# Later start of the FFN down-projection schedule and a larger ring of SiLU buffers

A Trainium2 kernel in raw Bass, reviewed for correctness before it was run.

## The reference

~~~python
import numpy as np
import jax
import jax.numpy as jnp
def _softmax(x, axis=-1):
    return jax.nn.softmax(x, axis=axis)
def _gelu(x):
    return jax.nn.gelu(x, approximate=True)
def _silu(x):
    return jax.nn.silu(x)
def _sigmoid(x):
    return jax.nn.sigmoid(x)
def _layernorm(x, axis=-1, eps=1e-05):
    m = jnp.mean(x, axis=axis, keepdims=True)
    v = jnp.var(x, axis=axis, keepdims=True)
    return (x - m) / jnp.sqrt(v + eps)
def _scatter_add(tgt, idx, src, axis=0):
    return tgt.at[idx].add(src)
def _segment_sum(src, seg, n):
    return jax.ops.segment_sum(src, seg, n)
kernel_name = 'mk_seq_postln_d1_jaxref_r8_3568e0'
def setup_inputs(seed: int=0):
    np.random.seed(seed)
    _w = jnp.asarray
    def _L0_attn_setup():
        import jax, jax.numpy as jnp
        import numpy as np
        D_MODEL = 128
        N_HEADS = 16
        D_K = D_MODEL // N_HEADS
        MAX_POS = 64
        ATT_SPAN = MAX_POS
        B, T = (4, 128)
        SCALE_FACTOR = 3
        def _heads(y):
            b, t, _ = y.shape
            return y.reshape(b, t, N_HEADS, D_K).transpose(0, 2, 1, 3)
        key = jax.random.key(seed)
        ks = jax.random.split(key, 16)
        init = lambda k, shape: jax.random.normal(k, shape, dtype=jnp.float32) * 0.02
        inp = {'x': jax.random.normal(ks[0], (B, T, D_MODEL), dtype=jnp.float32), 'Wq': init(ks[1], (D_MODEL, D_MODEL)), 'bq': jnp.zeros((D_MODEL,), jnp.float32), 'Wk': init(ks[2], (D_MODEL, D_MODEL)), 'bk': jnp.zeros((D_MODEL,), jnp.float32), 'Wv': init(ks[3], (D_MODEL, D_MODEL)), 'bv': jnp.zeros((D_MODEL,), jnp.float32), 'Wo': init(ks[4], (D_MODEL, D_MODEL)), 'bo': jnp.zeros((D_MODEL,), jnp.float32), 'Wpk': init(ks[5], (D_MODEL, D_MODEL)), 'bpk': jnp.zeros((D_MODEL,), jnp.float32), 'Wpq': init(ks[6], (D_MODEL, D_MODEL)), 'bpq': jnp.zeros((D_MODEL,), jnp.float32), 'rel_emb': init(ks[7], (2 * ATT_SPAN, D_MODEL))}
        return inp
    _L0_attn_in = _L0_attn_setup()
    def _L0_ffn_setup():
        import jax, jax.numpy as jnp
        import numpy as np
        DIM = 128
        HID = 256
        OUT = 128
        NE = 8
        TOPK = 2
        def _xavier(key, shape):
            fan_in, fan_out = (shape[-2], shape[-1])
            lim = jnp.sqrt(6.0 / (fan_in + fan_out))
            return jax.random.uniform(key, shape, jnp.float32, -lim, lim)
        key = jax.random.key(seed)
        ks = jax.random.split(key, 8)
        X = jax.random.normal(ks[0], (4, 128, DIM), jnp.float32)
        W1 = _xavier(ks[1], (NE, DIM, HID))
        W3 = _xavier(ks[2], (NE, DIM, HID))
        W2 = _xavier(ks[3], (NE, HID, OUT))
        b1 = jnp.zeros((NE, HID), jnp.float32)
        b3 = jnp.zeros((NE, HID), jnp.float32)
        b2 = jnp.zeros((NE, OUT), jnp.float32)
        Wg = _xavier(ks[4], (DIM, NE))
        bg = jnp.zeros((NE,), jnp.float32)
        Wf = _xavier(ks[5], (OUT, OUT))
        bf = jnp.zeros((OUT,), jnp.float32)
        return {'X': X, 'W1': W1, 'b1': b1, 'W3': W3, 'b3': b3, 'W2': W2, 'b2': b2, 'Wg': Wg, 'bg': bg, 'Wf': Wf, 'bf': bf}
    _L0_ffn_in = _L0_ffn_setup()
    _d = {'L0_attn_x': _L0_attn_in['x'], 'L0_attn_Wq': _L0_attn_in['Wq'], 'L0_attn_bq': _L0_attn_in['bq'], 'L0_attn_Wk': _L0_attn_in['Wk'], 'L0_attn_bk': _L0_attn_in['bk'], 'L0_attn_Wv': _L0_attn_in['Wv'], 'L0_attn_bv': _L0_attn_in['bv'], 'L0_attn_Wo': _L0_attn_in['Wo'], 'L0_attn_bo': _L0_attn_in['bo'], 'L0_attn_Wpk': _L0_attn_in['Wpk'], 'L0_attn_bpk': _L0_attn_in['bpk'], 'L0_attn_Wpq': _L0_attn_in['Wpq'], 'L0_attn_bpq': _L0_attn_in['bpq'], 'L0_attn_rel_emb': _L0_attn_in['rel_emb'], 'L0_ffn_W1': _L0_ffn_in['W1'], 'L0_ffn_b1': _L0_ffn_in['b1'], 'L0_ffn_W3': _L0_ffn_in['W3'], 'L0_ffn_b3': _L0_ffn_in['b3'], 'L0_ffn_W2': _L0_ffn_in['W2'], 'L0_ffn_b2': _L0_ffn_in['b2'], 'L0_ffn_Wg': _L0_ffn_in['Wg'], 'L0_ffn_bg': _L0_ffn_in['bg'], 'L0_ffn_Wf': _L0_ffn_in['Wf'], 'L0_ffn_bf': _L0_ffn_in['bf']}
    _x0 = _d['L0_attn_x']
    _d['L0_attn_x'] = jax.random.normal(jax.random.fold_in(jax.random.key(seed), 1), (2, 1024, 128), dtype=_x0.dtype)
    del _x0
    return _d
def reference(L0_attn_x, L0_attn_Wq, L0_attn_bq, L0_attn_Wk, L0_attn_bk, L0_attn_Wv, L0_attn_bv, L0_attn_Wo, L0_attn_bo, L0_attn_Wpk, L0_attn_bpk, L0_attn_Wpq, L0_attn_bpq, L0_attn_rel_emb, L0_ffn_W1, L0_ffn_b1, L0_ffn_W3, L0_ffn_b3, L0_ffn_W2, L0_ffn_b2, L0_ffn_Wg, L0_ffn_bg, L0_ffn_Wf, L0_ffn_bf):
    def _L0_attn_ref(x, Wq, bq, Wk, bk, Wv, bv, Wo, bo, Wpk, bpk, Wpq, bpq, rel_emb):
        import jax, jax.numpy as jnp
        import numpy as np
        D_MODEL = 128
        N_HEADS = 16
        D_K = D_MODEL // N_HEADS
        MAX_POS = 64
        ATT_SPAN = MAX_POS
        B, T = (4, 128)
        SCALE_FACTOR = 3
        def _heads(y):
            b, t, _ = y.shape
            return y.reshape(b, t, N_HEADS, D_K).transpose(0, 2, 1, 3)
        b, t, c = x.shape
        scale = 1.0 / jnp.sqrt(jnp.asarray(D_K * SCALE_FACTOR, x.dtype))
        Q = _heads(x @ Wq.T + bq)
        K = _heads(x @ Wk.T + bk)
        V = _heads(x @ Wv.T + bv)
        rel = jnp.arange(t)[None, :] - jnp.arange(t)[:, None]
        rel_pos = jnp.clip(rel + ATT_SPAN, 0, 2 * ATT_SPAN - 1)
        p2c_pos = jnp.clip(-rel + ATT_SPAN, 0, 2 * ATT_SPAN - 1)
        scores = jnp.einsum('bhqd,bhkd->bhqk', Q, K) * scale
        pos_key = (rel_emb @ Wpk.T + bpk).reshape(2 * ATT_SPAN, N_HEADS, D_K)
        c2p = jnp.einsum('bhqd,shd->bhqs', Q, pos_key) * scale
        c2p = jnp.take_along_axis(c2p, rel_pos[None, None, :, :], axis=-1)
        pos_query = (rel_emb @ Wpq.T + bpq).reshape(2 * ATT_SPAN, N_HEADS, D_K)
        p2c = jnp.einsum('bhkd,shd->bhks', K, pos_query) * scale
        p2c = jnp.take_along_axis(p2c, p2c_pos[None, None, :, :], axis=-1)
        p2c = jnp.swapaxes(p2c, -1, -2)
        scores = scores + c2p + p2c
        probs = jax.nn.softmax(scores, axis=-1)
        ctx = jnp.einsum('bhqk,bhkd->bhqd', probs, V)
        ctx = ctx.transpose(0, 2, 1, 3).reshape(b, t, c)
        return ctx @ Wo.T + bo
    def _L0_ffn_ref(X, W1, b1, W3, b3, W2, b2, Wg, bg, Wf, bf):
        import jax, jax.numpy as jnp
        import numpy as np
        DIM = 128
        HID = 256
        OUT = 128
        NE = 8
        TOPK = 2
        def _xavier(key, shape):
            fan_in, fan_out = (shape[-2], shape[-1])
            lim = jnp.sqrt(6.0 / (fan_in + fan_out))
            return jax.random.uniform(key, shape, jnp.float32, -lim, lim)
        gating = jax.nn.softmax(X @ Wg + bg, axis=-1)
        top_k_indices = jnp.argsort(gating, axis=-1)[..., -TOPK:]
        h1 = jnp.einsum('bsd,edh->bseh', X, W1) + b1
        h3 = jnp.einsum('bsd,edh->bseh', X, W3) + b3
        h = jax.nn.silu(h1 * h3)
        expert_outputs = jnp.einsum('bseh,eho->bseo', h, W2) + b2
        topk_out = jnp.take_along_axis(expert_outputs, top_k_indices[..., None], axis=2)
        topk_w = jnp.take_along_axis(gating, top_k_indices, axis=-1)
        mixed = jnp.sum(topk_w[..., None] * topk_out, axis=2)
        return mixed @ Wf + bf
    x = L0_attn_x
    x = _layernorm(x + _L0_attn_ref(x, L0_attn_Wq, L0_attn_bq, L0_attn_Wk, L0_attn_bk, L0_attn_Wv, L0_attn_bv, L0_attn_Wo, L0_attn_bo, L0_attn_Wpk, L0_attn_bpk, L0_attn_Wpq, L0_attn_bpq, L0_attn_rel_emb), axis=-1)
    x = _layernorm(x + _L0_ffn_ref(x, L0_ffn_W1, L0_ffn_b1, L0_ffn_W3, L0_ffn_b3, L0_ffn_W2, L0_ffn_b2, L0_ffn_Wg, L0_ffn_bg, L0_ffn_Wf, L0_ffn_bf), axis=-1)
    return x
_drawn_inputs = setup_inputs
def setup_inputs(seed=0):
    import zlib
    import numpy as np
    out = dict(_drawn_inputs(seed))
    spreads = {'L0_attn_bq': (0.0, 0.8),
     'L0_attn_bk': (0.0, 0.8),
     'L0_attn_bv': (0.0, 0.1),
     'L0_attn_bo': (0.0, 0.1),
     'L0_attn_bpk': (0.0, 0.8),
     'L0_attn_bpq': (0.0, 0.8),
     'L0_ffn_b1': (0.0, 0.273),
     'L0_ffn_b3': (0.0, 0.277),
     'L0_ffn_b2': (0.0, 0.1),
     'L0_ffn_bg': (0.0, 0.1),
     'L0_ffn_bf': (0.0, 0.1)}
    factors = {'L0_attn_Wq': 8.0,
     'L0_attn_Wk': 8.0,
     'L0_attn_Wv': 8.0,
     'L0_attn_Wpk': 8.0,
     'L0_attn_Wpq': 8.0,
     'L0_attn_rel_emb': 8.0}
    for name, (base, spread) in spreads.items():
        noise = np.random.default_rng([zlib.crc32(name.encode()), seed]).standard_normal(out[name].shape)
        drawn = base * np.exp(spread * noise) if base else spread * noise
        out[name] = jnp.asarray(drawn.astype(out[name].dtype))
    for name, factor in factors.items():
        out[name] = (out[name] * factor).astype(out[name].dtype)
    return out
~~~

## The kernel before

This version passed the check below.

Parts that the change does not touch are left out, as marked.

~~~python
import concourse.bass as bass
from concourse import mybir
from contextlib import ExitStack
F32 = mybir.dt.float32
BF16 = mybir.dt.bfloat16
ALU = mybir.AluOpType
ACT = mybir.ActivationFunctionType
AX_X = mybir.AxisListType.X
B, T, D = 2, 1024, 128
H, DK = 16, 8
P = 128
NT = T // P
UNITS = B * H
S = 128
HALF = S // 2
ROWS = 48
NEAR = 3 * P
QH = 512
SCALE = 1.0 / 24.0 ** 0.5
LOW = -3.0e38
NE, HID = 8, 256
EPS = 1e-5
B_L, A_L, B_R, A_R, BASE_ROWS, M_ROW, T_ROWS = 48, 51, 54, 57, 60, 64, 66
Q_ORDER, K_ORDER = (0, 0, 0, 1, 1, 2), (0, 1, 2, 0, 1, 0)
SLOTS_BEFORE, SLOTS_AFTER = 2, 2
# ... lines 26 to 34 left out
def prologue(nc, a, scr, keep):
    ctx = ExitStack()
    with ctx:
        def sb(name, shape, dt=F32):
            return ctx.enter_context(nc.sbuf_tensor(name, shape, dt))
        def sem(name):
            return ctx.enter_context(nc.semaphore(name))
# ... lines 42 to 64 left out
        ps = [ctx.enter_context(nc.psum_tensor(f"pp{i}", [P, QH], F32)) for i in range(8)]
# ... lines 66 to 76 left out
        CHUNKS = [(0, 0), (1, 0), (2, 0), (0, 1), (1, 1), (2, 1)]
        zrow = sb("zrow", [6, T], BF16)
        STEPS = 4 + 2 + 4 + 4 + 1 + 4 + 4
# ... lines 80 to 305 left out
def attention(nc, a, scr, keep):
    ctx = ExitStack()
    with ctx:
        def sb(name, shape, dt=F32):
            return ctx.enter_context(nc.sbuf_tensor(name, shape, dt))
        def sem(name):
            return ctx.enter_context(nc.semaphore(name))
# ... lines 313 to 329 left out
        nat = [ctx.enter_context(nc.psum_tensor(f"nat{i}", [P, T], F32)) for i in range(2)]
        tps = [ctx.enter_context(nc.psum_tensor(f"tps{i}", [P, QH], F32)) for i in range(2)]
        pv = ctx.enter_context(nc.psum_tensor("pv", [P, QH], F32))
        misc = ctx.enter_context(nc.psum_tensor("misc", [P, QH], F32))
# ... lines 334 to 348 left out
        LOADS = 3 + 3 + 2 + 2
        RAW_LOADS = 6
        def near_cols(t):
            return max(0, (t - 1) * P), min(T, (t + 2) * P)
        def far_pieces(t):
            lo, hi = near_cols(t)
            return [(i + 1, c0, c1) for i, (c0, c1) in enumerate(((0, lo), (hi, T))) if c1 > c0]
        FAR = [sum(len(far_pieces(t)) for t in range(n)) for n in range(NT + 1)]
# ... lines 357 to 363 left out
        PV_AT = {5: (1, 0), 7: (1, 1), 1: (2, 2), 3: (2, 3)}
        FIN_AT = 4
        MT_AT = 1
        RAW_AT = {2: 0, 3: 1, 5: 2, 6: 3}
        SUB_AT = {0: (0, 1), 1: (2, 3), 2: (4, 5), 3: (6, 7)}
        block = ctx.enter_context(nc.Block())
        @block.sync
        def _(sp):
            def load_parts(name, u, order, dsts, done):
# ... lines 373 to 377 left out
                else:
                    for r0, parts in ((0, 3), (24, 2), (40, 1)):
                        src = [[T, parts * DK], [1, T]]
                        if len(dsts[0].shape) == 3:
                            src = [[T, parts * DK], [0, 2], [1, T]]
                        sp.dma_start(dsts[0][r0:r0 + 8 * parts], bass.AP(scr[name], u * 3 * DK * T, src)).then_inc(done, 16)
# ... lines 384 to 445 left out
        def _(pe):
            pe.wait_ge(zeroed, 4)
            def natural(u, t):
# ... lines 449 to 459 left out
                for side, c0, c1 in ((0, 0, edge), (1, edge, T)):
                    for b0 in (0, QH):
                        l, r = max(c0, b0), min(c1, b0 + QH)
                        if r > l:
                            jobs.append((b0, l, lambda st_, l=l, r=r, side=side: nc.tensor.matmul(
                                o[:, l:r], q[0:BASE_ROWS, t * P:(t + 1) * P], k[0:BASE_ROWS, side, l:r],
                                start=st_, stop=False, skip_group_check=True)))
                for kt, p1, x0 in ((t - 1, P, 2 * P), (t, P, P), (t + 1, HALF, 0)):
                    if 0 <= kt < NT:
                        c = kt * P
                        jobs.append((c // QH * QH, c, lambda st_, kt=kt, p1=p1, x0=x0, c=c: nc.tensor.matmul(
                            o[:, c:c + p1], pk[0:p1, kt, x0:x0 + P], ident[0:p1, 0:p1],
                            start=False, stop=True, is_transpose=True, skip_group_check=True)))
# ... lines 473 to 477 left out
            def transposed(u, n):
# ... lines 479 to 484 left out
                G = near[u % 2]
                h0, h1 = half * QH, (half + 1) * QH
                first, last = True, None
                n0, n1 = max(h0, (kt - 1) * P), min(h1, kt * P + P + HALF)
                for side, c0, c1 in ((1, h0, min(h1, (kt - 1) * P)), (0, max(h0, kt * P + P + HALF), h1)):
                    if c1 > c0:
                        last = nc.tensor.matmul(o[:, c0 - h0:c1 - h0], k[0:T_ROWS, side, kt * P:(kt + 1) * P],
# ... lines 492 to 582 left out
                            act.wait_ge(finT_done, u - 1)
                        nc.scalar.activation(pvs[u % 2][:], pv[:], ACT.Copy).then_inc(pv_copied, 1)
                    if t in RAW_AT and unit(s + 2):
                        u, r = s + 2, RAW_AT[t]
                        kind, half = r // 2, r % 2
                        act.wait_ge(raw_done, 4 * u + r + 1)
                        if u >= 2:
                            act.wait_ge(skew_out[kind], 16 * (u - 1))
                        nc.scalar.activation(raw[u % 2][:, kind, 4 * half:4 * half + 4, :].rearrange("p t s -> p (t s)"),
                                             misc[:], ACT.Copy).then_inc(raw_copied, 1)
        @block.vector
        def _(v):
            v.wait_ge(zeroed, 4)
            nc.vector.memset(st[:], LOW).then_inc(m_step, 1)
            v.wait_ge(m_step, 1)
            steps = [1]
            def m_wait(ins):
                steps[0] += 1
                ins.then_inc(m_step, 1)
                v.wait_ge(m_step, steps[0])
            def finish(u):
                v.wait_ge(finT_done, u + 1)
                nc.vector.tensor_reduce(csum[:].rearrange("p (h t) n -> p h t n", h=2),
                                        misc[:].rearrange("p (t r h n) -> p h t n r", t=4, r=2, h=2)[:, :, :, 0:DK + 1, :],
                                        AX_X, ALU.add).then_inc(fin_step, 1)
                v.wait_ge(fin_step, 2 * u + 1)
                nc.vector.reciprocal(crec[:], csum[:, :, DK]).then_inc(fin_step, 1)
                v.wait_ge(fin_step, 2 * u + 2)
                b, h = u // H, u % H
                nc.vector.tensor_tensor(keep["ctx"][:, b * NT:(b + 1) * NT, h * DK:(h + 1) * DK],
                                        csum[:, :, 0:DK], crec[:].unsqueeze(2).to_broadcast([P, NT, DK]),
                                        ALU.mult).then_inc(fin_done, 1)
            for s in slots():
                for t in range(NT):
                    if unit(s):
                        u = s
                        v.wait_ge(nat_done, NT * u + t + 1)
                        if t in (0, NT // 2) and u >= 2:
                            v.wait_ge(t_done, 16 * (u - 2) + (10 if t == 0 else 16))
                        if t == 0 and u >= 1:
                            v.wait_ge(m_step, steps[0])
                        lo, hi = near_cols(t)
                        x0 = lo - (t - 1) * P
                        x1 = x0 + hi - lo
                        nc.vector.tensor_tensor_reduce(out=near[u % 2][:, t, x0:x1], in0=nat[t % 2][:, lo:hi],
                                                       in1=skew[u % 2][:, 0, t, x0:x1], scale=1.0, scalar=LOW,
                                                       op0=ALU.add, op1=ALU.max,
                                                       accum_out=st[:, t, 0:1]).then_inc(near_done, 1)
                        for piece, c0, c1 in far_pieces(t):
                            nc.vector.reduce_max(st[:, t, piece:piece + 1], nat[t % 2][:, c0:c1], AX_X)\
                                .then_inc(far_done, 1)
                    if t == FIN_AT and unit(s - 2):
                        finish(s - 2)
                    if t in SUB_AT and unit(s - 1):
                        u = s - 1
                        if t == 0:
                            v.wait_ge(m_hat_done, u + 1)
                        for i in SUB_AT[t]:
                            lo, hi = near_cols(i)
                            g = near[u % 2][:, i, lo - (i - 1) * P:hi - (i - 1) * P]
                            nc.vector.tensor_scalar(g, g, m_hat[:, i:i + 1], None, ALU.add).then_inc(sub_done, 1)
                if unit(s):
                    v.wait_ge(near_done, NT * (s + 1))
                    v.wait_ge(far_done, FAR[NT] * (s + 1))
                    m_wait(nc.vector.tensor_reduce(mx[:], st[:], AX_X, ALU.max))
                    if s >= 1:
                        v.wait_ge(mT_done, s)
                        v.wait_ge(m_done, s)
                    m_wait(nc.vector.tensor_scalar(mparts[:, :, 0], mx[:], -1.0, None, ALU.mult))
                    nc.vector.scalar_tensor_tensor(out=mparts[:, :, 1], in0=mx[:], scalar=-1.0, in1=mparts[:, :, 0],
                                                   op0=ALU.mult, op1=ALU.subtract).then_inc(m_done, 1)
                    v.wait_ge(m_done, s + 1)
                    nc.vector.tensor_tensor(m_hat[:], mparts[:, :, 0], mparts[:, :, 1], ALU.add).then_inc(m_hat_done, 1)
def ffn(nc, a, keep, out):
    ctx = ExitStack()
    NTOK = B * NT
    GROUPS = NTOK // 4
    GATE = 5
    HS = GATE + 7
    with ctx:
        def sb(name, shape, dt=F32):
            return ctx.enter_context(nc.sbuf_tensor(name, shape, dt))
        def sem(name):
            return ctx.enter_context(nc.semaphore(name))
        ident = keep["ident"]
        w1 = sb("w1", [P, NE, HID])
        w3 = sb("w3", [P, NE, HID])
        w2 = sb("w2", [P, NE, 2, D])
        b1 = sb("b1", [P, NE, 2])
        b3 = sb("b3", [P, NE, 2])
        wg = sb("wg", [P, NE])
        bg = sb("bg", [P, NE])
        wf = sb("wf", [P, D])
        bf = sb("bf", [P, D])
        b2rep = sb("b2rep", [P, D])
        tile_mask = sb("tile_mask", [P, NTOK])
        later = sb("later", [P, NE, NE])
        b2diag = sb("b2diag", [P, NTOK, D])
        xT = sb("xT2", [P, NTOK, P])
        y = sb("y", [P, NTOK, D])
        x1 = sb("x1", [P, NTOK, D])
        stats = sb("stats", [P, NTOK, 6])
        mv = sb("mv", [P, NTOK, 2])
        rstd = sb("rstd", [P, NTOK])
        logit = sb("logit", [P, NTOK, NE])
        gmax = sb("gmax", [P, NTOK])
        gate = sb("gate", [P, NTOK, NE])
        beats = sb("beats", [P, NTOK, NE, NE])
        ties = sb("ties", [P, NTOK, NE, NE])
        rank = sb("rank", [P, NTOK, NE])
        gw = sb("gw", [P, NTOK, NE])
        gwT = sb("gwT", [P, P])
        acc = sb("acc", [P, NTOK, D])
        h3b = [sb(f"h3b{i}", [P, QH]) for i in range(2)]
        hg = [sb(f"hg{i}", [P, QH]) for i in range(2)]
        hs = [sb(f"hs{i}", [P, QH]) for i in range(HS)]
        epsc = sb("epsc", [P, 1])
        warm = sb("warm", [P, 1])
        ps = [ctx.enter_context(nc.psum_tensor(f"pf{i}", [P, QH], F32)) for i in range(8)]
        UP = 5
        DOWN, SIDE = (5, 6), 7
        w_first, w_rest, w_gate, b_up = sem("w_first"), sem("w_rest"), sem("w_gate"), sem("b_up")
        w2_in, b2_in, wf_in, mk = sem("w2_in"), sem("b2_in"), sem("wf_in"), sem("mk")
        ctxT, ctxT_c, proj, yadd = sem("ctxT"), sem("ctxT_c"), sem("proj"), sem("yadd")
        dv, rs, rt, rr, x1_first, x1_rest, x1_bf = (sem(n) for n in ("dv", "rs", "rt", "rr", "x1_first", "x1_rest", "x1_bf"))
        x1T, x1T_c, lg, lgc = sem("x1T"), sem("x1T_c"), sem("lg"), sem("lgc")
        glog, gexp, gwd, gwTd, gwTc, bd = (sem(n) for n in ("glog", "gexp", "gwd", "gwTd", "gwTc", "bd"))
        up, h3c, hgd, hsd, down, mixed = (sem(n) for n in ("up", "h3c", "hgd", "hsd", "down", "mixed"))
        mixT, mixT_c, fin, fy, rs2, rt2, rr2 = (sem(n) for n in ("mixT", "mixT_c", "fin", "fy", "rs2", "rt2", "rr2"))
        od_first, od_last, stored = sem("od_first"), sem("od_last"), sem("stored")
        block = ctx.enter_context(nc.Block())
        units = [(g, e, c) for g in range(GROUPS) for e in range(NE) for c in range(2)]
        PER_GROUP = 2 * NE
        LAST = len(units) - 1
        entries = []
        for g in range(GROUPS):
            for e in (0, 1, 2, 3, 4, NE, 5, 6, 7):
                n = PER_GROUP * g + (12 if e == NE else 2 * e + 3)
                entries.append((g, e, max(n, GATE + 5 + len(entries))))
        ENTRY = {(g, e): k for k, (g, e, _) in enumerate(entries)}
        NEXT_X1 = {0: 1, 1: 2, 3: 3}
        MIXT_AT, FINAL_AT, OUT_AT = PER_GROUP + 4, PER_GROUP + 6, PER_GROUP + 7
        ROOTS_AT = LAST - 7 + 1
        @block.sync
        def _(sp):
            w1v, w3v = (a["L0_ffn_" + n].rearrange("e d h -> d e h") for n in ("W1", "W3"))
            sp.dma_start(w3[:, 0:2], w3v[:, 0:2]).then_inc(w_first, 16)
            sp.dma_start(w1[:, 0:2], w1v[:, 0:2]).then_inc(w_first, 16)
            with nc.allow_non_contiguous_dma(reason="bias columns"):
                sp.dma_start(b3[:], a["L0_ffn_b3"].rearrange("e (c p) -> p e c", p=P)).then_inc(b_up, 16)
                sp.dma_start(b1[:], a["L0_ffn_b1"].rearrange("e (c p) -> p e c", p=P)).then_inc(b_up, 16)
            sp.dma_start(wg[:], a["L0_ffn_Wg"]).then_inc(w_gate, 16)
            sp.dma_start(bg[:], a["L0_ffn_bg"].partition_broadcast(P)).then_inc(w_gate, 16)
            sp.dma_start(w3[:, 2:NE], w3v[:, 2:NE]).then_inc(w_rest, 16)
            sp.dma_start(w1[:, 2:NE], w1v[:, 2:NE]).then_inc(w_rest, 16)
            sp.dma_start(w2[:], a["L0_ffn_W2"].rearrange("e (c p) o -> p e c o", p=P)).then_inc(w2_in, 16)
            for i in range(NTOK):
                sp.dma_start(b2rep[i * NE:(i + 1) * NE, :], a["L0_ffn_b2"]).then_inc(b2_in, 16)
            sp.dma_start(wf[:], a["L0_ffn_Wf"]).then_inc(wf_in, 16)
            sp.dma_start(bf[:], a["L0_ffn_bf"].partition_broadcast(P)).then_inc(wf_in, 16)
            ov = out.rearrange("b (t p) d -> p (b t) d", p=P)
            for g in range(GROUPS):
                if g < GROUPS - 1:
                    sp.wait_ge(od_first, 4 * g + 4)
                else:
                    sp.wait_ge(od_last, 4)
                sp.dma_start(ov[:, 4 * g:4 * g + 4, :], y[:, 4 * g:4 * g + 4, :]).then_inc(stored, 16)
            sp.wait_ge(stored, 16 * GROUPS)
        @block.gpsimd
        def _(pool):
            nc.gpsimd.memset(epsc[:], EPS).then_inc(mk, 1)
            head_mask(nc, pool, tile_mask, mk, 1)
            nc.gpsimd.memset(later[:], 1.0).then_inc(mk, 1)
            pool.wait_ge(mk, 5)
            nc.gpsimd.affine_select(out=later[:], in_=later[:], compare_op=ALU.is_ge, fill=0.0, base=-1,
                                    pattern=[[-1, NE], [1, NE]], channel_multiplier=0).then_inc(mk, 1)
            for g in range(2, GROUPS):
                pool.wait_ge(rr, g + 1)
                for i in range(4 * g, 4 * g + 4):
                    nc.gpsimd.tensor_scalar(x1[:, i, :], y[:, i, :], mv[:, i, 0:1], rstd[:, i:i + 1],
                                            ALU.subtract, ALU.mult).then_inc(x1_rest, 1)
            pool.wait_ge(b2_in, 16 * NTOK)
            for i in range(NTOK):
                nc.gpsimd.tensor_scalar(b2diag[:, i, :], b2rep[:], tile_mask[:, i:i + 1], 0.0, ALU.mult, ALU.add)\
                    .then_inc(bd, 1)
            pool.wait_ge(wf_in, 32)
            pool.wait_ge(x1_first, 8)
            pool.wait_ge(x1T, GROUPS)
            pool.wait_ge(x1_rest, 4 * (GROUPS - 2))
            nc.gpsimd.tensor_tensor(x1[:], x1[:], bf[:].unsqueeze(1).to_broadcast([P, NTOK, D]), ALU.add)\
                .then_inc(x1_bf, 1)
            for g in range(GROUPS - 1):
                pool.wait_ge(rr2, g + 1)
                for i in range(4 * g, 4 * g + 4):
                    nc.gpsimd.tensor_scalar(y[:, i, :], y[:, i, :], mv[:, i, 0:1], rstd[:, i:i + 1],
                                            ALU.subtract, ALU.mult).then_inc(od_first, 1)
        @block.tensor
        def _(pe):
            def transposes(g, src, bank, done):
                for i in range(4):
                    last = nc.tensor.transpose(ps[bank][:, i * P:(i + 1) * P], src[:, 4 * g + i, :], ident[:])
                last.then_inc(done, 1)
            def project(g):
                pe.wait_ge(ctxT_c, g + 1)
                for i in range(4):
                    last = nc.tensor.matmul(ps[4 + g][:, i * P:(i + 1) * P], xT[:, 4 * g + i, :], keep["woT"][:],
                                            start=True, stop=True)
                last.then_inc(proj, 1)
            def down_entry(k):
                g, e, _ = entries[k]
                if k >= 2:
                    pe.wait_ge(mixed, 4 * (k - 1))
                o = ps[DOWN[k % 2]]
                if e == NE:
                    last = nc.tensor.matmul(o[:], gwT[:], b2diag[:, 4 * g:4 * g + 4, :], start=True, stop=True)
                else:
                    m = PER_GROUP * g + 2 * e
                    pe.wait_ge(hsd, m + 2)
                    for i in range(4):
                        for c in range(2):
                            last = nc.tensor.matmul(o[:, i * P:(i + 1) * P], hs[(m + c) % HS][:, i * P:(i + 1) * P],
                                                    w2[:, e, c, :], start=c == 0, stop=c == 1)
                last.then_inc(down, 1)
            def mixed_back(g, bank):
                pe.wait_ge(mixed, 4 * (ENTRY[g, NE - 1] + 1))
                transposes(g, acc, bank, mixT)
            def final(g, bank):
                pe.wait_ge(mixT_c, g + 1)
                for i in range(4):
                    last = nc.tensor.matmul(ps[bank][:, i * P:(i + 1) * P], xT[:, 4 * g + i, :], wf[:],
                                            start=True, stop=True)
                last.then_inc(fin, 1)
            transposes(0, keep["ctx"], 0, ctxT)
            transposes(1, keep["ctx"], 1, ctxT)
            project(0)
            transposes(2, keep["ctx"], 2, ctxT)
            project(1)
            transposes(3, keep["ctx"], 3, ctxT)
            project(2)
            project(3)
            pe.wait_ge(x1_first, 4)
            transposes(0, x1, 3, x1T)
            pe.wait_ge(x1T_c, 1)
            pe.wait_ge(w_first, 32)
            k = 0
            for n, (g, e, c) in enumerate(units):
                if n == 4:
                    pe.wait_ge(w_rest, 32)
                if n % PER_GROUP == 0 and 0 < g:
                    pe.wait_ge(x1T_c, g + 1)
                for j, w in ((2 * n, w3), (2 * n + 1, w1)):
                    if j >= UP:
                        if (j - UP) % 2 == 0:
                            pe.wait_ge(h3c, (j - UP) // 2 + 1)
                        else:
                            pe.wait_ge(hgd, (j - UP) // 2 + 1)
                    nc.tensor.matmul(ps[j % UP][:], w[:, e, c * P:(c + 1) * P], xT[:, 4 * g:4 * g + 4, :],
                                     start=True, stop=True).then_inc(up, 1)
                if n in NEXT_X1:
                    m = NEXT_X1[n]
                    if m == 1:
                        pe.wait_ge(x1_first, 8)
                        pe.wait_ge(yadd, 4)
                    else:
                        pe.wait_ge(x1_rest, 4 * (m - 1))
                        pe.wait_ge(x1T_c, m)
                    transposes(m, x1, SIDE, x1T)
                if n == GATE - 1:
                    pe.wait_ge(w_gate, 32)
                    pe.wait_ge(x1T_c, GROUPS)
                    for i in range(NTOK):
                        last = nc.tensor.matmul(ps[SIDE][:, i * NE:(i + 1) * NE], xT[:, i, :], wg[:], start=True, stop=True)
                    last.then_inc(lg, 1)
                    pe.wait_ge(w2_in, 16)
                if n == GATE + 5:
                    pe.wait_ge(gwd, 1)
                    nc.tensor.transpose(ps[SIDE][:, 0:P], gw[:].rearrange("p t e -> p (t e)"), ident[:]).then_inc(gwTd, 1)
                if n == entries[ENTRY[0, NE]][2]:
                    pe.wait_ge(gwTc, 1)
                    pe.wait_ge(bd, NTOK)
                while k < len(entries) and entries[k][2] == n:
                    down_entry(k)
                    k += 1
                if n > MIXT_AT - 1 and n % PER_GROUP == MIXT_AT % PER_GROUP:
                    mg = n // PER_GROUP - 1
                    if mg >= 1:
                        pe.wait_ge(fy, mg)
                    else:
                        pe.wait_ge(wf_in, 32)
                    mixed_back(mg, SIDE)
                if n > FINAL_AT - 1 and n % PER_GROUP == FINAL_AT % PER_GROUP:
                    final(n // PER_GROUP - 1, SIDE)
            down_entry(len(entries) - 1)
            mixed_back(GROUPS - 1, 0)
            final(GROUPS - 1, 1)
        @block.scalar
        def _(act):
            def copy_group(g, bank, done):
                nc.scalar.activation(xT[:, 4 * g:4 * g + 4, :].rearrange("p t d -> p (t d)"), ps[bank][:], ACT.Copy)\
                    .then_inc(done, 1)
            def root(g, ready, done):
                act.wait_ge(ready, g + 1)
                nc.scalar.activation(rstd[:, 4 * g:4 * g + 4], mv[:, 4 * g:4 * g + 4, 1], ACT.Sqrt, bias=epsc[:])\
                    .then_inc(done, 1)
            def silu(m):
                act.wait_ge(hgd, m + 1)
                if m >= HS:
                    g, e, _ = units[m - HS]
                    act.wait_ge(down, ENTRY[g, e] + 1)
                nc.scalar.activation(hs[m % HS][:], hg[m % 2][:], ACT.Silu).then_inc(hsd, 1)
            act.wait_ge(mk, 1)
            nc.scalar.activation(warm[:], epsc[:], ACT.Sqrt)
            for g in range(GROUPS):
                act.wait_ge(ctxT, g + 1)
                copy_group(g, g, ctxT_c)
            root(0, rs, rt)
            root(1, rs, rt)
            act.wait_ge(proj, 1)
            act.wait_ge(x1T, 1)
            copy_group(0, 3, x1T_c)
            root(2, rs, rt)
            root(3, rs, rt)
            act.wait_ge(proj, GROUPS)
            act.wait_ge(b_up, 32)
            for n, (g, e, c) in enumerate(units):
                act.wait_ge(up, 2 * n + 1)
                if n >= 2:
                    act.wait_ge(hgd, n - 1)
                nc.scalar.activation(h3b[n % 2][:], ps[2 * n % UP][:], ACT.Identity, bias=b3[:, e, c:c + 1])\
                    .then_inc(h3c, 1)
                if n in NEXT_X1:
                    act.wait_ge(x1T, NEXT_X1[n] + 1)
                    copy_group(NEXT_X1[n], SIDE, x1T_c)
                if n >= 1:
                    silu(n - 1)
                if n == GATE + 1:
                    act.wait_ge(glog, 1)
                    nc.scalar.activation(gate[:], logit[:], ACT.Exp).then_inc(gexp, 1)
                if n == GATE + 5:
                    act.wait_ge(gwTd, 1)
                    nc.scalar.activation(gwT[:], ps[SIDE][:, 0:P], ACT.Copy).then_inc(gwTc, 1)
                if n > MIXT_AT - 1 and n % PER_GROUP == MIXT_AT % PER_GROUP:
                    mg = n // PER_GROUP - 1
                    act.wait_ge(mixT, mg + 1)
                    copy_group(mg, SIDE, mixT_c)
                if n == ROOTS_AT:
                    for g in range(GROUPS - 1):
                        root(g, rs2, rt2)
            silu(LAST)
            nc.scalar.activation(warm[:], epsc[:], ACT.Sqrt)
            act.wait_ge(mixT, GROUPS)
            copy_group(GROUPS - 1, 0, mixT_c)
            root(GROUPS - 1, rs2, rt2)
        @block.vector
        def _(v):
            count = [0]
            def step(ins):
                count[0] += 1
                ins.then_inc(dv, 1)
                v.wait_ge(dv, count[0])
            def norm_stats(g, done):
                for i in range(4 * g, 4 * g + 4):
                    last = nc.vector.bn_stats(stats[:, i, :], y[:, i, :])
                step(last)
                for i in range(4 * g, 4 * g + 4):
                    last = nc.vector.bn_aggr(mv[:, i, :], stats[:, i, :])
                last.then_inc(done, 1)
            def one_over(g, roots, done):
                v.wait_ge(roots, g + 1)
                nc.vector.reciprocal(rstd[:, 4 * g:4 * g + 4], rstd[:, 4 * g:4 * g + 4]).then_inc(done, 1)
            def residual(g):
                v.wait_ge(proj, g + 1)
                nc.vector.tensor_tensor(y[:, 4 * g:4 * g + 4, :].rearrange("p t d -> p (t d)"), ps[4 + g][:],
                                        keep["xb"][:, 4 * g:4 * g + 4, :].rearrange("p t d -> p (t d)"),
                                        ALU.add).then_inc(yadd, 1)
                v.wait_ge(yadd, g + 1)
                norm_stats(g, rs)
            def mix(k):
                g, e, _ = entries[k]
                v.wait_ge(down, k + 1)
                if e > 0:
                    v.wait_ge(mixed, 4 * k)
                o = ps[DOWN[k % 2]]
                if e == NE:
                    whole = acc[:, 4 * g:4 * g + 4, :].rearrange("p t d -> p (t d)")
                    nc.vector.tensor_tensor(whole, o[:], whole, ALU.add).then_inc(mixed, 4)
                    return
                for i in range(4):
                    tt = 4 * g + i
                    if e == 0:
                        nc.vector.tensor_scalar(acc[:, tt, :], o[:, i * P:(i + 1) * P], gw[:, tt, e:e + 1], None,
                                                ALU.mult).then_inc(mixed, 1)
                    else:
                        nc.vector.scalar_tensor_tensor(out=acc[:, tt, :], in0=o[:, i * P:(i + 1) * P],
                                                       scalar=gw[:, tt, e:e + 1], in1=acc[:, tt, :],
                                                       op0=ALU.mult, op1=ALU.add).then_inc(mixed, 1)
            def output_stats(g, bank):
                v.wait_ge(fin, g + 1)
                if g == 0:
                    v.wait_ge(x1_bf, 1)
                nc.vector.tensor_tensor(y[:, 4 * g:4 * g + 4, :].rearrange("p t d -> p (t d)"), ps[bank][:],
                                        x1[:, 4 * g:4 * g + 4, :].rearrange("p t d -> p (t d)"), ALU.add).then_inc(fy, 1)
                v.wait_ge(fy, g + 1)
                norm_stats(g, rs2)
            residual(0)
            residual(1)
            one_over(0, rt, rr)
            v.wait_ge(rr, 1)
            for i in range(4):
                nc.vector.tensor_scalar(x1[:, i, :], y[:, i, :], mv[:, i, 0:1], rstd[:, i:i + 1],
                                        ALU.subtract, ALU.mult).then_inc(x1_first, 1)
            one_over(1, rt, rr)
            v.wait_ge(rr, 2)
            for i in range(4, 8):
                nc.vector.tensor_scalar(x1[:, i, :], y[:, i, :], mv[:, i, 0:1], rstd[:, i:i + 1],
                                        ALU.subtract, ALU.mult).then_inc(x1_first, 1)
            residual(2)
# ... lines 1000 to 1004 left out
            for n, (g, e, c) in enumerate(units):
# ... lines 1006 to 1009 left out
                nc.vector.scalar_tensor_tensor(out=hg[n % 2][:], in0=ps[(2 * n + 1) % UP][:], scalar=b1[:, e, c:c + 1],
                                               in1=h3b[n % 2][:], op0=ALU.add, op1=ALU.mult).then_inc(hgd, 1)
                if n == GATE:
                    v.wait_ge(lg, 1)
                    nc.vector.tensor_tensor(logit[:], ps[SIDE][:, 0:NTOK * NE].rearrange("p (t e) -> p t e", e=NE),
                                            bg[:].unsqueeze(1).to_broadcast([P, NTOK, NE]), ALU.add).then_inc(lgc, 1)
                    v.wait_ge(lgc, 1)
                    step(nc.vector.tensor_reduce(gmax[:], logit[:], AX_X, ALU.max))
                    nc.vector.tensor_tensor(logit[:], logit[:], gmax[:].unsqueeze(2).to_broadcast([P, NTOK, NE]),
                                            ALU.subtract).then_inc(glog, 1)
                if n == GATE + 1:
                    v.wait_ge(gexp, 1)
                    step(nc.vector.tensor_reduce(gmax[:], gate[:], AX_X, ALU.add))
# ... lines 1023 to 1028 left out
                    nc.vector.tensor_tensor(beats[:], other, mine, ALU.is_gt)
                if n == GATE + 2:
                    step(nc.vector.tensor_tensor(ties[:], other, mine, ALU.is_equal))
                    lat = later[:].rearrange("p e f -> p (e f)").unsqueeze(1).to_broadcast([P, NTOK, NE * NE])
                    step(nc.vector.tensor_tensor(fl(ties), fl(ties), lat, ALU.mult))
                if n == GATE + 3:
                    step(nc.vector.tensor_tensor(fl(beats), fl(beats), fl(ties), ALU.add))
                if n == GATE + 4:
                    step(nc.vector.tensor_reduce(rank[:], beats[:], AX_X, ALU.add))
                    step(nc.vector.tensor_scalar(rank[:], rank[:], 1.5, None, ALU.is_lt))
                    nc.vector.tensor_tensor(gw[:], gate[:], rank[:], ALU.mult).then_inc(gwd, 1)
                    v.wait_ge(gwd, 1)
                while k < len(entries) and entries[k][2] + 1 == n:
                    mix(k)
                    k += 1
                if n > OUT_AT - 1 and n % PER_GROUP == OUT_AT % PER_GROUP:
                    output_stats(n // PER_GROUP - 1, SIDE)
                if n == ROOTS_AT + 1:
                    for og in range(GROUPS - 1):
                        one_over(og, rt2, rr2)
            for rest in range(k, len(entries)):
                mix(rest)
            output_stats(GROUPS - 1, 1)
# ... lines 1052 to 1056 left out
NAMES = ["L0_attn_x", "L0_attn_Wq", "L0_attn_bq", "L0_attn_Wk", "L0_attn_bk", "L0_attn_Wv", "L0_attn_bv",
# ... lines 1058 to 1060 left out
def build(nc, a, out):
    scr = {
        "qparts": nc.dram_tensor("qparts", [UNITS, 3, DK, T], BF16, kind="Internal"),
        "kparts": nc.dram_tensor("kparts", [UNITS, 3, DK, T], BF16, kind="Internal"),
        "far": nc.dram_tensor("far_rows", [UNITS, 4, 3, T], BF16, kind="Internal"),
        "v": nc.dram_tensor("v_units", [UNITS, P, NT * 32], F32, kind="Internal"),
        "tab": nc.dram_tensor("pos_parts", [3, P, 2 * S], BF16, kind="Internal"),
        "ring": nc.dram_tensor("skew_ring", [2, 2, NT * P, 2 * S], F32, kind="Internal"),
    }
    ctx = ExitStack()
    with ctx:
        keep = {}
        for name, shape, dt in (("ident", [P, P], F32), ("identb", [P, P], BF16), ("cmask", [P, S], F32),
                                ("pmask", [P, S], F32), ("woT", [P, P], F32), ("xb", [P, B * NT, D], F32),
                                ("ctx", [P, B * NT, D], F32)):
            keep[name] = ctx.enter_context(nc.sbuf_tensor(name, shape, dt))
        keep["tab"] = ctx.enter_context(nc.sbuf_tensor("tab", [ROWS, 2, H, S], BF16))
        keep["qst"] = [ctx.enter_context(nc.sbuf_tensor(f"qst{i}", [T_ROWS, T], BF16)) for i in range(4)]
        keep["kst"] = [ctx.enter_context(nc.sbuf_tensor(f"kst{i}", [T_ROWS, 2, T], BF16)) for i in range(4)]
# ... lines 1080 to 1082 left out
def kernel(**inputs):
# ... lines 1084 to 1088 left out
    for name in NAMES:
        x = np.ascontiguousarray(inputs[name])
        arrays[f"in_{name}"] = x
        args[name] = nc.dram_tensor(f"in_{name}", x.shape, mybir.dt.from_np(x.dtype), kind="ExternalInput").ap()
    out = nc.dram_tensor("out_0_dram", (B, T, D), F32, kind="ExternalOutput").ap()
# ... lines 1094 to 1096 left out
~~~

## The change

The FFN phase computes the up-projections for 64 (group, expert, half) units and interleaves down-projection entries, which need the routing weights `gw`. The change names the unit where down work may begin, `FIRST_DOWN = GATE + 8`, in place of the implicit `GATE + 5`. The gate chain on the Vector engine and the transpose of `gw` then get three more units of slack before the Tensor engine needs them. The ring `hs` grows to `FIRST_DOWN + 2` tiles so that SiLU outputs can wait for the later down-projections.

~~~diff
--- before.py
+++ after.py
@@ -657,9 +657,10 @@
     ctx = ExitStack()
     NTOK = B * NT
     GROUPS = NTOK // 4
     GATE = 5
-    HS = GATE + 7
+    FIRST_DOWN = GATE + 8
+    HS = FIRST_DOWN + 2
     with ctx:
         def sb(name, shape, dt=F32):
             return ctx.enter_context(nc.sbuf_tensor(name, shape, dt))
         def sem(name):
@@ -717,9 +718,9 @@
         entries = []
         for g in range(GROUPS):
             for e in (0, 1, 2, 3, 4, NE, 5, 6, 7):
                 n = PER_GROUP * g + (12 if e == NE else 2 * e + 3)
-                entries.append((g, e, max(n, GATE + 5 + len(entries))))
+                entries.append((g, e, max(n, FIRST_DOWN + len(entries))))
         ENTRY = {(g, e): k for k, (g, e, _) in enumerate(entries)}
         NEXT_X1 = {0: 1, 1: 2, 3: 3}
         MIXT_AT, FINAL_AT, OUT_AT = PER_GROUP + 4, PER_GROUP + 6, PER_GROUP + 7
         ROOTS_AT = LAST - 7 + 1
@@ -853,9 +854,9 @@
                     for i in range(NTOK):
                         last = nc.tensor.matmul(ps[SIDE][:, i * NE:(i + 1) * NE], xT[:, i, :], wg[:], start=True, stop=True)
                     last.then_inc(lg, 1)
                     pe.wait_ge(w2_in, 16)
-                if n == GATE + 5:
+                if n == FIRST_DOWN:
                     pe.wait_ge(gwd, 1)
                     nc.tensor.transpose(ps[SIDE][:, 0:P], gw[:].rearrange("p t e -> p (t e)"), ident[:]).then_inc(gwTd, 1)
                 if n == entries[ENTRY[0, NE]][2]:
                     pe.wait_ge(gwTc, 1)
@@ -917,9 +918,9 @@
                     silu(n - 1)
                 if n == GATE + 1:
                     act.wait_ge(glog, 1)
                     nc.scalar.activation(gate[:], logit[:], ACT.Exp).then_inc(gexp, 1)
-                if n == GATE + 5:
+                if n == FIRST_DOWN:
                     act.wait_ge(gwTd, 1)
                     nc.scalar.activation(gwT[:], ps[SIDE][:, 0:P], ACT.Copy).then_inc(gwTc, 1)
                 if n > MIXT_AT - 1 and n % PER_GROUP == MIXT_AT % PER_GROUP:
                     mg = n // PER_GROUP - 1
~~~

## The check

The check is the build for the chip, then a run in the instruction-level simulator with its race detector on. The run must end, and the outputs must be finite and agree with the reference within bounds. The ways it can end:

A. it passes
B. a data race: two accesses to the same memory (SBUF, PSUM or DRAM) that nothing orders, a PSUM bank conflict among them
C. a semaphore race: a wait that different increments can meet, or an increment or clear that is not ordered with a wait and can change what the wait sees
D. deadlock or hang: instructions wait on each other for ever, whether the build finds the cycle, the simulator stops, or the run times out
E. NaN or inf turns up in an output or on the way
F. wrong values: finite, but they differ from the reference by more than the check allows
G. a read of memory that was never written or still holds another tile's data, or an access out of bounds
H. the build refuses the kernel: no space, an operand or instruction that the hardware rules do not allow, or a check of the builder such as low-precision accumulation
I. the chip stops the program with an error

## The review, before the run

**Numbers after the change.** `FIRST_DOWN` is 13 and `HS` is 15. `PER_GROUP` is 16, and units run from n = 0 to 63. `MIXT_AT`, `FINAL_AT` and `OUT_AT` stay at 20, 22 and 23.

**Entry schedule.** `max(n, FIRST_DOWN + len(entries))` governs all of group 0. Its nine entries, k = 0 to 8, land at n = 13, 14, 15, 16, 17, 18, 19, 20, 21. Expert 7 of group 0 is k = 8, at n = 21. In the old version the same entry was at `max(17, 10 + 8)` = 18. Group 1 starts at 22, 23, 24, 25 and is back on its natural schedule from k = 12 (n = 25).

**Least trusted place: `mixed_back(0, SIDE)` on the Tensor engine at n = 20.**
- The guard `n % PER_GROUP == MIXT_AT % PER_GROUP` fires at n = 20 with mg = 0.
- `mg >= 1` is false, so PE waits only on `wf_in` and then calls `mixed_back`.
- That executes `pe.wait_ge(mixed, 4 * (ENTRY[g, NE - 1] + 1))`. `ENTRY[0, 7]` is 8, so it waits for `mixed >= 36`.
- Each entry adds 4 to `mixed`, counting the `e == NE` entry, which adds 4 at once. So 36 needs entries 0 to 8 all mixed.
- At n = 20 the loop `while k < len(entries) and entries[k][2] == n` has issued only entries 0 to 7. `down_entry(8)` comes at n = 21, later in the same in-order PE program.
- `mix(8)` waits on `down >= 9`, which PE has not produced. The ceiling on `mixed` is 32, below 36.

PE therefore waits on a value that depends on its own later instruction.

The margin is narrower still. Vector mixes an entry when `entries[k][2] + 1 == n`, after that unit's `hg` work. Mixing entry 7 therefore falls in unit 21, whose up matmuls PE has not issued, so `mixed` probably stops at 28. The last entry of group 0 must be at n = 19 or earlier, which means `FIRST_DOWN` at most 11. The old value was 10.

The other engines then stop too. ScalarE at n = 20 waits for `mixT >= 1`, and Vector waits for unit 21. GpSimd waits on `rr2`, and sync waits on `od_first`. No other engine increments `mixed`.

**Anything failing sooner?**
- `hs` reuse: `silu(15)` runs in ACT's unit 16 and waits for `down >= 1`, issued at n = 13. `silu(17)` waits for entry 1 (n = 14) and `silu(19)` for entry 2 (n = 15). Every overwrite follows its readers. Safe.
- `hs` reads: entry 7 needs `hsd >= 14`, long satisfied by unit 20.
- Gate chain: Vector increments `gwd` in unit 9. PE waits for it at 13, and ACT waits for `gwTd` at 13. Both were moved together, so there is no cycle.
- `SIDE` bank: the logits are read before `gwd`, so the `gw` transpose at 13 is ordered after that read. The `gwT` copy is ordered by `gwTc`, which PE waits on at n = 18. Safe.
- `DOWN` banks: `pe.wait_ge(mixed, 4 * (k - 1))` frees the bank two entries back. Entry 7 needs 24, reached by Vector's unit 19. Safe.
- UP banks: the `h3c` and `hgd` waits are untouched.
- SBUF: three more tiles of 2 KiB per partition bring the FFN tensors to about 115 KiB, plus about 50 KiB visible in `keep`. That fits the roughly 208 KiB usable that the Trainium skill's SBUF page gives.
- Shapes, dtypes and numerics are unchanged, and no new operand forms appear.

Groups 1 to 3 would be fine: their last entries are at 33, 49 and after the loop, against `mixed_back` at 36, 52 and after the loop. Group 0 is enough to stop the run.

Chances: A 3%, B 1%, C 1%, D 93%, E 0%, F 1%, G 0%, H 1%, I 0%.

Forecast: D

## The result

The version deadlocked.

~~~text
DeadlockException: Deadlock detected!
simulate(): machine quiescent with 34 timeline(s) still parked — deadlock:
  core 0 I-12378: parked on SemWait { wait: SyncWait { sync_type: semaphore, id: 197, ant_name: Some("od_first"), wait_mode: sem_ge_imm, wait_value: Some(4), wait_reg: None }, receive_overhead_ns: 0 }
  core 0 I-12431: parked on SemWait { wait: SyncWait { sync_type: semaphore, id: 196, ant_name: Some("rr2"), wait_mode: sem_ge_imm, wait_value: Some(1), wait_reg: None }, receive_overhead_ns: 35 }
  core 0 I-12432: parked on DeviceAcquire { device: Engine { engine: Pool, component: WAIT_STAGE }, role: OTHER, parts: DeviceParts { mask: 65535, mode: 0 } }
  core 0 I-12433: parked on DeviceAcquire { device: Engine { engine: Pool, component: WAIT_STAGE }, role: OTHER, parts: DeviceParts { mask: 65535, mode: 0 } }
  core 0 I-12434: parked on DeviceAcquire { device: Engine { engine: Pool, component: WAIT_STAGE }, role: OTHER, parts: DeviceParts { mask: 65535, mode: 0 } }
  core 0 I-12436: parked on DeviceAcquire { device: Engine { engine: Pool, component: WAIT_STAGE }, role: OTHER, parts: DeviceParts { mask: 65535, mode: 0 } }
  core 0 I-12437: parked on DeviceAcquire { device: Engine { engine: Pool, component: WAIT_STAGE }, role: OTHER, parts: DeviceParts { mask: 65535, mode: 0 } }
  core 0 I-12438: parked on DeviceAcquire { device: Engine { engine: Pool, component: WAIT_STAGE }, role: OTHER, parts: DeviceParts { mask: 65535, mode: 0 } }
  core 0 I-12439: parked on DeviceAcquire { device: Engine { engine: Pool, component: WAIT_STAGE }, role: OTHER, parts: DeviceParts { mask: 65535, mode: 0 } }
  core 0 I-12441: parked on DeviceAcquire { device: Engine { engine: Pool, component: WAIT_STAGE }, role: OTHER, parts: DeviceParts { mask: 65535, mode: 0 } }
  core 0 I-12684: parked on DeviceAcquire { device: Engine { engine: PE, component: WAIT_STAGE }, role: OTHER, parts: DeviceParts { mask: 65535, mode: 0 } }
  core 0 I-12684: parked on SemWait { wait: SyncWait { sync_type: semaphore, id: 189, ant_name: Some("mixed"), wait_mode: sem_ge_imm, wait_value: Some(36), wait_reg: None }, receive_overhead_ns: 29 }
  core 0 I-12685: parked on DeviceAcquire { device: Engine { engine: PE, component: WAIT_STAGE }, role: OTHER, parts: DeviceParts { mask: 65535, mode: 0 } }
  core 0 I-12686: parked on DeviceAcquire { device: Engine { engine: PE, component: WAIT_STAGE }, role: OTHER, parts: DeviceParts { mask: 65535, mode: 0 } }
  core 0 I-12687: parked on DeviceAcquire { device: Engine { engine: 
~~~

## The repair

A later version passed the same check. Against the failing version:

~~~diff
--- before.py
+++ after.py
@@ -716,20 +716,20 @@
         PER_GROUP = 2 * NE
         LAST = len(units) - 1
         entries = []
         for g in range(GROUPS):
             for e in (0, 1, 2, 3, 4, NE, 5, 6, 7):
                 n = PER_GROUP * g + (12 if e == NE else 2 * e + 3)
                 entries.append((g, e, max(n, FIRST_DOWN + len(entries))))
         ENTRY = {(g, e): k for k, (g, e, _) in enumerate(entries)}
         NEXT_X1 = {0: 1, 1: 2, 3: 3}
-        MIXT_AT, FINAL_AT, OUT_AT = PER_GROUP + 4, PER_GROUP + 6, PER_GROUP + 7
-        ROOTS_AT = LAST - 7 + 1
+        MIXT_AT, FINAL_AT, OUT_AT = PER_GROUP + 7, PER_GROUP + 9, PER_GROUP + 10
+        ROOTS_AT = LAST - 4
         @block.sync
         def _(sp):
             w1v, w3v = (a["L0_ffn_" + n].rearrange("e d h -> d e h") for n in ("W1", "W3"))
             sp.dma_start(w3[:, 0:2], w3v[:, 0:2]).then_inc(w_first, 16)
             sp.dma_start(w1[:, 0:2], w1v[:, 0:2]).then_inc(w_first, 16)
             with nc.allow_non_contiguous_dma(reason="bias columns"):
                 sp.dma_start(b3[:], a["L0_ffn_b3"].rearrange("e (c p) -> p e c", p=P)).then_inc(b_up, 16)
                 sp.dma_start(b1[:], a["L0_ffn_b1"].rearrange("e (c p) -> p e c", p=P)).then_inc(b_up, 16)
             sp.dma_start(wg[:], a["L0_ffn_Wg"]).then_inc(w_gate, 16)
~~~

## Why

**The lines.** The change set `FIRST_DOWN = GATE + 8` (13) and scheduled entries with `max(n, FIRST_DOWN + len(entries))`. It left `MIXT_AT, FINAL_AT, OUT_AT = PER_GROUP + 4, PER_GROUP + 6, PER_GROUP + 7` (20, 22, 23) where they were. In group 0 the lower bound wins for all nine entries, so entries 0 to 8 fall at n = 13 to 21. The last, k = 8, is expert 7 at n = 21. Before the change it was at max(17, 18) = 18.

**Order in the PE program.**
- At n = 20 PE issues unit 20's up matmuls, then `down_entry(7)`.
- Still at n = 20, `mixed_back(0, SIDE)` runs `pe.wait_ge(mixed, 4 * (ENTRY[g, NE - 1] + 1))`, which is 4 * (8 + 1) = 36.
- `down_entry(8)` stands at n = 21, after that wait.

Each entry adds 4 to `mixed`, so 36 needs entry 8 mixed. `mix(8)` first runs `v.wait_ge(down, k + 1)`, which is `down` ≥ 9, and only `down_entry(8)` supplies the ninth increment. PE therefore waits for Vector, and Vector can only be released by an instruction that PE has not reached.

**The message.** I-12684 is parked on `mixed` with `wait_value: Some(36)`, and it also appears under PE's WAIT_STAGE. In the printed code one other place waits for 36: `down_entry(10)` on PE, at n = 23. `mix(9)` on Vector has e = 0 and so skips its wait on `mixed`. PE meets `mixed_back(0)` before n = 23, so that is the wait shown. `od_first` at 4 is sync's first store. `rr2` at 1 is GpSimd's last loop. Both depend on later FFN output and are consequences.

**The repair.** It sets the three points to 23, 25 and 26, the same shift of three that `FIRST_DOWN` received. `down_entry(8)` at n = 21 now precedes `mixed_back(0)` at n = 23, and Vector mixes entry 8 in unit 22. The units 18, 19, 20 of the passing version (last entry, its mix, `mixed_back(0)`) become 21, 22, 23. This cures the cycle: no wait is dropped or weakened.

The rest of the repair follows from that move; these counts are not run.
- `FINAL_AT` left at 22 would make `final(0)` wait for `mixT_c` before the transposes that lead to it.
- `OUT_AT` left at 23 would hold Vector in unit 23 for `fin` from PE's n = 25. There PE first meets `down_entry(12)`, which needs `mixed` ≥ 44 and so `mix(10)`, in Vector's unit 24.
- `ROOTS_AT` left at 57 would make ScalarE wait in unit 57 for the third `rs2`. That now comes from `output_stats(2)` in Vector's unit 58, behind an `hg` that reads the `h3b` ScalarE writes in unit 58. `LAST - 4` is 59, after it.

No line of the repair is unrelated. `HS` and the moved `gw` transpose are unchanged in it and had no part in the hang.

**Not settled.** The message is cut off, so the waits of ScalarE and Vector and the value `mixed` had reached are not shown. By the schedule it is probably 28: `mix(7)` belongs to Vector's unit 21, whose up matmuls PE never issued. Lines 1006 to 1009 of Vector's loop are left out.

## On a chip

Yes: the wait is unsatisfiable in the program itself, and the Trainium skill's TensorE page says matmuls stay in program order with only weight loads pulled ahead, so PE cannot reach `down_entry(8)` early. The kernel would hang; the skill's page on debugging hangs lists unsatisfiable semaphore waits as a cause and describes an execute timeout. This rests on the code and those pages, and no chip run is shown.

## The review in hindsight

The review was right in letter and mechanism. The deciding step was recomputing the entry table with `FIRST_DOWN` = 13, which put `down_entry(8)` at n = 21, and then comparing that with the unmoved `MIXT_AT` of 20. It turned `pe.wait_ge(mixed, 4 * (ENTRY[g, NE - 1] + 1))` into 36, the value the tool printed, and capped the reachable count at 32 from the entries PE had issued. It also named the `rr2` and `od_first` waits as consequences, and both appear in the message.

Its statements that `mixed` probably stops at 28 and about where ScalarE and Vector stand remain inferences, since the message is cut. Its bound of `FIRST_DOWN` at most 11 follows from the arithmetic but was not run. It did not follow the dependent points `FINAL_AT`, `OUT_AT` and `ROOTS_AT` to what a repair would have to move; that did not affect the forecast.

## What to carry to other kernels

When one stage of a hand-written software pipeline is delayed, recompute the trip of its last item and compare it with every later stage placed by a separate constant. For each wait, find the increment that completes its count and check that no instruction needed for that increment stands after the wait in the same engine's program. Here a shift of three trips in the producers against a consumer left at its old trip was enough to hang, and the version that passed moved the consumer and the stages behind it as well.
